# Rounding of the first convolution's packed sums on the Scalar engine, and the dtype of the `first` buffer

A Trainium2 kernel in raw Bass, reviewed for correctness before it was run.

## The reference

~~~python
import numpy as np
import jax
import jax.numpy as jnp
def _softmax(x, axis=-1):
    return jax.nn.softmax(x, axis=axis)
def _gelu(x):
    return jax.nn.gelu(x, approximate=True)
def _silu(x):
    return jax.nn.silu(x)
def _sigmoid(x):
    return jax.nn.sigmoid(x)
def _layernorm(x, axis=-1, eps=1e-05):
    m = jnp.mean(x, axis=axis, keepdims=True)
    v = jnp.var(x, axis=axis, keepdims=True)
    return (x - m) / jnp.sqrt(v + eps)
def _scatter_add(tgt, idx, src, axis=0):
    return tgt.at[idx].add(src)
def _segment_sum(src, seg, n):
    return jax.ops.segment_sum(src, seg, n)
kernel_name = 'mk_conv_preact_d2_conv_nchw256_r4_c5e8cd'
def setup_inputs(seed: int=0):
    np.random.seed(seed)
    _w = jnp.asarray
    def _rec_inputs():
        import jax
        import jax.numpy as jnp
        _gk = jax.random.key(seed)
        x = -0.0002023 + 1 * jax.random.normal(jax.random.fold_in(_gk, 1), (32, 64, 28, 28), jnp.float32)
        return x
    x = _rec_inputs()
    def _L0_conv_setup():
        import jax, jax.numpy as jnp
        import numpy as np
        PARALLEL = 4
        EPS = 1e-05
        @jax.custom_vjp
        def binarize(x):
            return jnp.sign(x)
        def _bin_fwd(x):
            return (jnp.sign(x), x)
        def _bin_bwd(x, g):
            return (g * (jnp.abs(x) <= 1.0).astype(g.dtype),)
        binarize.defvjp(_bin_fwd, _bin_bwd)
        def bconv3x3(x, w, groups, stride=1):
            return jax.lax.conv_general_dilated(binarize(x), binarize(w), window_strides=(stride, stride), padding=[(1, 1), (1, 1)], feature_group_count=groups, dimension_numbers=('NCHW', 'OIHW', 'NCHW'))
        def batchnorm(x, scale, bias, mean, var):
            inv = scale * jax.lax.rsqrt(var + EPS)
            return x * inv[None, :, None, None] + (bias - mean * inv)[None, :, None, None]
        key = jax.random.key(seed)
        ks = jax.random.split(key, 12)
        f32 = jnp.float32
        return {'x': jax.random.normal(ks[0], (32, 64, 28, 28), dtype=f32), 'w1': jax.random.normal(ks[1], (256, 64, 3, 3), dtype=f32), 'bn1_scale': jax.random.uniform(ks[2], (256,), dtype=f32), 'bn1_bias': jax.random.normal(ks[3], (256,), dtype=f32), 'bn1_mean': jax.random.normal(ks[4], (256,), dtype=f32), 'bn1_var': jax.random.uniform(ks[5], (256,), dtype=f32), 'w2': jax.random.normal(ks[6], (256, 64, 3, 3), dtype=f32), 'bn2_scale': jax.random.uniform(ks[7], (256,), dtype=f32), 'bn2_bias': jax.random.normal(ks[8], (256,), dtype=f32), 'bn2_mean': jax.random.normal(ks[9], (256,), dtype=f32), 'bn2_var': jax.random.uniform(ks[10], (256,), dtype=f32), 'lambdas': jax.random.uniform(ks[11], (4,), dtype=f32)}
    _L0_conv_all = _L0_conv_setup()
    _L0_conv_in = {k: v for k, v in _L0_conv_all.items() if k in ('w1', 'bn1_scale', 'bn1_bias', 'bn1_mean', 'bn1_var', 'w2', 'bn2_scale', 'bn2_bias', 'bn2_mean', 'bn2_var', 'lambdas')}
    del _L0_conv_all
    def _L1_conv_setup():
        import jax, jax.numpy as jnp
        import numpy as np
        SELECTED_CLASSES = 5
        EPS = 1e-05
        key = jax.random.key(seed)
        k1, k2, k3 = jax.random.split(key, 3)
        x = jax.random.normal(k1, (8, 64, 32, 32), dtype=jnp.float32)
        masks = jax.random.uniform(k2, (8, 128, 128), dtype=jnp.float32)
        conv_w = jax.random.normal(k3, (1, 3, 7, 7), dtype=jnp.float32) * 0.05
        in_gamma = jnp.ones((64,), dtype=jnp.float32)
        in_beta = jnp.zeros((64,), dtype=jnp.float32)
        return {'x': x, 'masks': masks, 'conv_w': conv_w, 'in_gamma': in_gamma, 'in_beta': in_beta}
    _L1_conv_all = _L1_conv_setup()
    _L1_conv_in = {k: v for k, v in _L1_conv_all.items() if k in ('masks', 'conv_w', 'in_gamma', 'in_beta')}
    del _L1_conv_all
    return {'x': x, 'L0_conv_w1': _L0_conv_in['w1'], 'L0_conv_bn1_scale': _L0_conv_in['bn1_scale'], 'L0_conv_bn1_bias': _L0_conv_in['bn1_bias'], 'L0_conv_bn1_mean': _L0_conv_in['bn1_mean'], 'L0_conv_bn1_var': _L0_conv_in['bn1_var'], 'L0_conv_w2': _L0_conv_in['w2'], 'L0_conv_bn2_scale': _L0_conv_in['bn2_scale'], 'L0_conv_bn2_bias': _L0_conv_in['bn2_bias'], 'L0_conv_bn2_mean': _L0_conv_in['bn2_mean'], 'L0_conv_bn2_var': _L0_conv_in['bn2_var'], 'L0_conv_lambdas': _L0_conv_in['lambdas'], 'L1_conv_masks': _L1_conv_in['masks'], 'L1_conv_conv_w': _L1_conv_in['conv_w'], 'L1_conv_in_gamma': _L1_conv_in['in_gamma'], 'L1_conv_in_beta': _L1_conv_in['in_beta']}
def reference(x, L0_conv_w1, L0_conv_bn1_scale, L0_conv_bn1_bias, L0_conv_bn1_mean, L0_conv_bn1_var, L0_conv_w2, L0_conv_bn2_scale, L0_conv_bn2_bias, L0_conv_bn2_mean, L0_conv_bn2_var, L0_conv_lambdas, L1_conv_masks, L1_conv_conv_w, L1_conv_in_gamma, L1_conv_in_beta):
    import jax
    import jax.numpy as jnp
    def _L0_conv_ref(x, w1, bn1_scale, bn1_bias, bn1_mean, bn1_var, w2, bn2_scale, bn2_bias, bn2_mean, bn2_var, lambdas):
        import jax, jax.numpy as jnp
        import numpy as np
        PARALLEL = 4
        EPS = 1e-05
        @jax.custom_vjp
        def binarize(x):
            return jnp.sign(x)
        def _bin_fwd(x):
            return (jnp.sign(x), x)
        def _bin_bwd(x, g):
            return (g * (jnp.abs(x) <= 1.0).astype(g.dtype),)
        binarize.defvjp(_bin_fwd, _bin_bwd)
        def bconv3x3(x, w, groups, stride=1):
            return jax.lax.conv_general_dilated(binarize(x), binarize(w), window_strides=(stride, stride), padding=[(1, 1), (1, 1)], feature_group_count=groups, dimension_numbers=('NCHW', 'OIHW', 'NCHW'))
        def batchnorm(x, scale, bias, mean, var):
            inv = scale * jax.lax.rsqrt(var + EPS)
            return x * inv[None, :, None, None] + (bias - mean * inv)[None, :, None, None]
        identity = x
        xr = jnp.tile(x, (1, PARALLEL, 1, 1))
        out = bconv3x3(xr, w1, groups=PARALLEL, stride=1)
        out = jax.nn.relu(batchnorm(out, bn1_scale, bn1_bias, bn1_mean, bn1_var))
        out = bconv3x3(out, w2, groups=PARALLEL, stride=1)
        out = batchnorm(out, bn2_scale, bn2_bias, bn2_mean, bn2_var)
        B, C, H, W = out.shape
        planes = C // PARALLEL
        out = out * jnp.repeat(lambdas, planes)[None, :, None, None]
        out = out.reshape(B, PARALLEL, planes, H, W).sum(axis=1)
        return jax.nn.relu(out + identity)
    def _L1_conv_ref(x, masks, conv_w, in_gamma, in_beta):
        import jax, jax.numpy as jnp
        import numpy as np
        SELECTED_CLASSES = 5
        EPS = 1e-05
        B, C, H, W = x.shape
        m = masks[:, None, :, :] if masks.ndim == 3 else masks
        m = jax.image.resize(m, (B, 1, H, H), method='bilinear')
        mid = x * m
        avg_out = jnp.mean(mid, axis=1, keepdims=True)
        max_out = jnp.max(mid, axis=1, keepdims=True)
        atten = jnp.concatenate([avg_out, max_out, m], axis=1)
        atten = jax.lax.conv_general_dilated(atten, conv_w, window_strides=(1, 1), padding=[(3, 3), (3, 3)], dimension_numbers=('NCHW', 'OIHW', 'NCHW'))
        atten = jax.nn.sigmoid(atten)
        out = mid * atten
        mu = jnp.mean(out, axis=(2, 3), keepdims=True)
        var = jnp.var(out, axis=(2, 3), keepdims=True)
        rn = (out - mu) * jax.lax.rsqrt(var + EPS)
        rn = rn * in_gamma[None, :, None, None] + in_beta[None, :, None, None]
        return jax.nn.relu(SELECTED_CLASSES * rn)
    def _gn(v, G=32, eps=1e-05):
        B_, C_, H_, W_ = v.shape
        g = v.reshape(B_, G, C_ // G, H_, W_)
        m = jnp.mean(g, axis=(2, 3, 4), keepdims=True)
        s = jnp.var(g, axis=(2, 3, 4), keepdims=True)
        return ((g - m) / jnp.sqrt(s + eps)).reshape(v.shape)
    def _ln_c(v, eps=1e-06):
        m = jnp.mean(v, axis=1, keepdims=True)
        s = jnp.var(v, axis=1, keepdims=True)
        return (v - m) / jnp.sqrt(s + eps)
    def _ln_t(v, eps=1e-05):
        m = jnp.mean(v, axis=-1, keepdims=True)
        s = jnp.var(v, axis=-1, keepdims=True)
        return (v - m) / jnp.sqrt(s + eps)
    def _to_tokens(v):
        B_, C_, H_, W_ = v.shape
        return v.reshape(B_, C_, H_ * W_).transpose(0, 2, 1)
    def _from_tokens(t, like):
        B_, C_, H_, W_ = like.shape
        return t.transpose(0, 2, 1).reshape(B_, C_, H_, W_)
    x = x + _L0_conv_ref(_gn(x), L0_conv_w1, L0_conv_bn1_scale, L0_conv_bn1_bias, L0_conv_bn1_mean, L0_conv_bn1_var, L0_conv_w2, L0_conv_bn2_scale, L0_conv_bn2_bias, L0_conv_bn2_mean, L0_conv_bn2_var, L0_conv_lambdas)
    x = x + _L1_conv_ref(_gn(x), L1_conv_masks, L1_conv_conv_w, L1_conv_in_gamma, L1_conv_in_beta)
    return x
_drawn_inputs = setup_inputs
def setup_inputs(seed=0):
    import zlib
    import numpy as np
    out = dict(_drawn_inputs(seed))
    spreads = {'L1_conv_in_gamma': (1.0, 0.2), 'L1_conv_in_beta': (0.0, 0.627)}
    factors = {'L1_conv_masks': 3.774}
    for name, (base, spread) in spreads.items():
        noise = np.random.default_rng([zlib.crc32(name.encode()), seed]).standard_normal(out[name].shape)
        drawn = base * np.exp(spread * noise) if base else spread * noise
        out[name] = jnp.asarray(drawn.astype(out[name].dtype))
    for name, factor in factors.items():
        out[name] = (out[name] * factor).astype(out[name].dtype)
    return out
~~~

## The kernel before

This version passed the check below.

Parts that the change does not touch are left out, as marked.

~~~python
from contextlib import ExitStack
import numpy as np
import concourse.bass as bass
from concourse import mybir
ALU = mybir.AluOpType
ACT = mybir.ActivationFunctionType
AX_X = mybir.AxisListType.X
F32 = mybir.dt.float32
BF16 = mybir.dt.bfloat16
F16 = mybir.dt.float16
P = 128
B, C, H, W = 32, 64, 28, 28
HW = H * W
HALF = HW // 2
RH = H // 2
TOP = RH + 1
NT = B // 2
G = 4
PW = W + 2
PAD = (H + 2) * PW
KS = 9
CH = 4
CP = CH * W
NJ = H // CH
MB, MH, MW = 8, 128, 128
KW = 7
NCH = 3
EPS = 1e-5
ROUND = 1.5 * 2.0 ** 23
IMG = 2046.0
GATE = 1024.0
BASE = 1324.0
MID = 144.0 / GATE
REACH = 600.0
SELECTED = 5.0
K_PAIR = 0
K_JOIN = K_PAIR + P
K_FIRST = K_JOIN + P
K_RH = K_FIRST
K_ID = K_RH + H
K_MEAN = K_ID + P
K_FOLD = K_MEAN + 2
K_SEL = K_FOLD + P
K_RW = K_SEL + 64
K_N = K_RW + CH * CP
Q_SCALE, Q_BIAS, Q_MEAN, Q_VAR, Q_LAM, Q_GAMMA, Q_BETA, Q_N = 0, 4, 8, 12, 16, 18, 19, 20
CLEARED = 5
BIG = 1024
LOW = 512 - HALF
AT_GROUP = 496
AT_ATT = 392
def wait(eng, sem, count):
    if count > 0:
        eng.wait_ge(sem, count)
def has(t):
    return 0 <= t < NT
def build(nc, x, w1, w2, par, scale1, masks, band_w, cst, out):
    x_v = x.rearrange("(t i) c h w -> t (i c) (h w)", i=2)
    out_v = out.rearrange("(t i) c h w -> t (i c) (h w)", i=2)
    m_dram = nc.dram_tensor("mask_rows", (B, HW), F32, kind="Internal").ap()
    a_dram = nc.dram_tensor("attention_rows", (B, HW), F32, kind="Internal").ap()
    a_group = a_dram.rearrange("(g b) (j n) -> g j b n", b=4, n=CP)
    ctx = ExitStack()
    with ctx:
        def sb(name, shape, dt):
            return ctx.enter_context(nc.sbuf_tensor(name, shape, dt))
        def sem(name):
            return ctx.enter_context(nc.semaphore(name))
        X = sb("X", [P, NT, HW], F32)
        o = sb("o", [P, NT, HW], F32)
        signs = sb("signs", [P, HW], F16)
        E = sb("E", [P, 2, PAD], F16)
        round1 = sb("round1", [P, HW], F32)
        first = sb("first", [P, 2, HW], F16)
        round2 = sb("round2", [P, 2, HW], F16)
        gate0 = sb("gate0", [P, 2, HW], F16)
        S2 = sb("S2", [P, 2, 2, PAD], F16)
        RD = sb("RD", [P, 2, 2, 2, HW], F16)
        acc0 = sb("acc0", [P, 2, HW], F32)
        mask_b = sb("mask_b", [P, 2, HW], F32)
        att_b = sb("att_b", [P, 2, HW], F32)
        picks = sb("picks", [4 * NJ, 4 * NJ, 64], F32)
        red = sb("red", [CP, 2, NCH, NJ + 2, 4], F32)
        att_s = sb("att_s", [4 * NJ, CP], F32)
        bnst = sb("bnst", [P, 3, NT, 2, 6], F32)
        mv = sb("mv", [P, 3, NT, 2], F32)
        dm = sb("dm", [P, 2, NT], F32)
        veps = sb("veps", [P, 2, NT], F32)
        nm1 = sb("nm1", [P, NT], F32)
        ve1 = sb("ve1", [P, NT], F32)
        r1 = sb("r1", [P, NT], F32)
        nmr1 = sb("nmr1", [P, NT], F32)
        dm2 = sb("dm2", [P, NT], F32)
        b1 = sb("b1", [P, NT], F32)
        nm2 = sb("nm2", [P, NT], F32)
        ve2 = sb("ve2", [P, NT], F32)
        r2 = sb("r2", [P, NT], F32)
        nmr2 = sb("nmr2", [P, NT], F32)
        ve3 = sb("ve3", [P, NT], F32)
        r3 = sb("r3", [P, NT], F32)
        nsc3 = sb("nsc3", [P, NT], F32)
        sc3 = sb("sc3", [P, NT], F32)
        bi3 = sb("bi3", [P, NT], F32)
        w1t = sb("w1t", [P, 2, KS, P], F16)
        w2t = sb("w2t", [P, 9, 2 * 64], F16)
        wa = sb("wa", [P, 2, 2, 3, 64], BF16)
        join_w = sb("join_w", [P, P], F16)
        half_w = sb("half_w", [P, P], F16)
        cs = sb("cs", [P, K_N], F32)
        band = sb("band", [CP, NCH * 3 * CH, W], F32)
        prm = sb("prm", [P, Q_N], F32)
        pv = sb("pv", [P, 4], F32)
        rs = sb("rs", [P, 4], F32)
        inv = sb("inv", [P, 4], F32)
        shf = sb("shf", [P, 4], F32)
        mshift = sb("mshift", [P, 4], F32)
        ainv = sb("ainv", [P, 2], F32)
        near = sb("near", [P, 2], F32)
        at_near = sb("at_near", [P, 2], F32)
        thr = sb("thr", [P, 2], F32)
        flip_row = sb("flip_row", [P, P], F16)
        flip_col = sb("flip_col", [P, 2], F32)
        alpha = sb("alpha", [P, 2], F32)
        alpha_s = sb("alpha_s", [P, 2], F32)
        rest = sb("rest", [P, 2, 2], F32)
        part = sb("part", [P, 3, 2], BF16)
        kap = sb("kap", [P, 2], F32)
        kaps = sb("kaps", [P, 1], F32)
        beta = sb("beta", [P, 1], F32)
        g5 = sb("g5", [P, 2], F32)
        ng5 = sb("ng5", [P, 1], F32)
        mhalf = sb("mhalf", [P, 8], F32)
        warm = sb("warm", [P, HALF], F16)
        idle = sb("idle", [P, 4], F32)
        mh = sb("mh", [MW, MB, H], F32)
        mhw = sb("mhw", [CP, MB + 2, NJ], F32)
        mlo = sb("mlo", [CP, MB, NJ], F32)
        mT = sb("mT", [CP, B, NJ], F32)
        mR = sb("mR", [CP, 2, CP], F32)
        def late(t, n, rows=P):
            return o[0:rows, :, :].rearrange("p t n -> p (t n)")[:, t * HW:t * HW + n]
        w1f = late(4, 2 * KS * P).rearrange("p (q n) -> p q n", q=2)
        w2f = late(7, 2 * 9 * 64)
        mfull = late(9, MB * MW, MH).rearrange("p (b w) -> p b w", w=MW)
        scale_row = sb("scale_row", [1, 2 * P], F32)
        row_s = sb("row_s", [1, 2 * P], F16)
        ones_row = sb("ones_row", [1, P], F16)
        w1s = sb("w1s", [P, 2, KS, P], F16)
        scale_s = sb("scale_s", [P, 2 * P], F16)
        w2s = sb("w2s", [P, 9, 2 * 64], F16)
        big = [ctx.enter_context(nc.psum_tensor(f"big{i}", [P, BIG], F32)) for i in range(3)]
        small = [ctx.enter_context(nc.psum_tensor(f"small{i}", [P, 512], F32)) for i in range(2)]
        SLOT = {"c2_0": 0, "c1_1": 0, "c1_0": 1, "y": 1, "c2_1": 2, "join": 2}
        def sums(name, first_half=0, halves=2):
            at = LOW + HALF * first_half
            return big[SLOT[name]][:, at:at + halves * HALF]
        def c1(t, q):
            return "c2_1" if t == 0 and q == 1 else f"c1_{q}"
        def inside(padded, row=0, rows=H):
            at = padded[:, PW + 1 + row * PW:PW + 1 + (row + rows - 1) * PW + W]
            return bass.AP(at.tensor, at.offset, [list(at.ap[0]), [PW, rows], [1, W]])
        def group1_at(n):
            a, z = BATCHES[n]
            at = AT_GROUP if n < 3 else AT_GROUP - 16
            return small[1 if n < 3 else 0][:, at:at + 2 * (z - a)]
        def group2_at():
            return small[0][:, AT_GROUP:AT_GROUP + 2]
        x_in = [sem(f"x_in{t}") for t in range(NT)]
        w1_in = [sem(f"w1_in{q}") for q in range(2)]
        w2_in, par_in, cst_in, mask_in, band_in = (
            sem(n) for n in ("w2_in", "par_in", "cst_in", "mask_in", "band_in"))
        cst_rest, row_in, half_ones = sem("cst_rest"), sem("row_in"), sem("half_ones")
        row_signed, row_spread, ones_ready = sem("row_signed"), sem("row_spread"), sem("ones_ready")
        top1, parted_top, gated_top = sem("top1"), sem("parted_top"), sem("gated_top")
        w1_signs, w1_ready, join_ready = sem("w1_signs"), sem("w1_ready"), sem("join_ready")
        scale_sign = sem("scale_sign")
        w2_signs, w2_sums, w2_flips, w2_ready, col_read = (
            sem(n) for n in ("w2_signs", "w2_sums", "w2_flips", "w2_ready", "col_read"))
        cleared, prep, prep_pow, bn1_ready = sem("cleared"), sem("prep"), sem("prep_pow"), sem("bn1_ready")
        parts_ready, mix_ready, beta_ready, beta_sum = (
            sem(n) for n in ("parts_ready", "mix_ready", "beta_ready", "beta_sum"))
        mask_h, mask_hs, mask_hw, mask_mix, mask_turned, mask_rows = (
            sem(n) for n in ("mask_h", "mask_hs", "mask_hw", "mask_mix", "mask_turned", "mask_rows"))
        mask_stored, half_ready, mix_prep = sem("mask_stored"), sem("half_ready"), sem("mix_prep")
        stats = [sem(f"stats{i}") for i in range(3)]
        local = [sem(f"local{i}") for i in range(3)]
        group1, group2 = sem("group1"), sem("group2")
        mean1, mean2 = sem("mean1"), sem("mean2")
        steps1, steps2 = sem("steps1"), sem("steps2")
        var1, var2 = sem("var1"), sem("var2")
        rstd1, rstd2, shift2 = sem("rstd1"), sem("rstd2"), sem("shift2")
        bias1, shift1, square1 = sem("bias1"), sem("shift1"), sem("square1")
        signed, joined, packed = sem("signed"), sem("joined"), sem("packed")
        conv1_done, rounded1, whole1, parted1 = sem("conv1_done"), sem("rounded1"), sem("whole1"), sem("parted1")
        gated0, gated = sem("gated0"), sem("gated")
        conv2_done, rounded2, whole2, split = sem("conv2_done"), sem("rounded2"), sem("whole2"), sem("split")
        y_done, y_added, block_relu, x1_ready = (
            sem(n) for n in ("y_done", "y_added", "block_relu", "x1_ready"))
        mask_bc = [sem(f"mask_bc{i}") for i in range(2)]
        norm2, u_ready, turned, maxed, pooled, mask_col = (
            sem(n) for n in ("norm2", "u_ready", "turned", "maxed", "pooled", "mask_col"))
        att_done, sigm, att_stored = sem("att_done"), sem("sigm"), sem("att_stored")
        warm_ready, att_spread, picks_ready = sem("warm_ready"), sem("att_spread"), sem("picks_ready")
        att_bc = [sem(f"att_bc{i}") for i in range(2)]
# ... lines 205 to 208 left out
        BATCHES = [(0, 1), (1, 2), (2, 4), (4, 6), (6, 9), (9, 12), (12, 16)]
        BATCH_STEP = {2: 3, 4: 4, 7: 5, 10: 6}
        X_END = {1: (4, 5), 2: (6,), 3: (7, 8), 4: (10,), 5: (11,), 7: (13,), 9: (15,)}
        X_MID = {4: (9,), 6: (12,), 8: (14,)}
        def batch(t):
            return next(n for n, (a, z) in enumerate(BATCHES) if a <= t < z)
        POOL_MASKS = NT - 1
        POOL_ATTENDS = NT - 2
        POOL_SUMS = NT - 3
        block = ctx.enter_context(nc.Block())
        @block.sync
        def _(sp):
# ... lines 221 to 223 left out
            def load_mask(t):
                if not has(t):
                    return
                wait(sp, u_ready, t - 1)
                for i in range(2):
                    sp.dma_start(mask_b[64 * i:64 * i + 64, t % 2, :],
# ... lines 230 to 234 left out
            def load_attention(t):
                if not has(t):
                    return
                sp.wait_ge(att_stored, (t // 2 + 1) * 16)
                wait(sp, o_ready, t - 1)
                for i in range(2):
                    sp.dma_start(att_b[64 * i:64 * i + 64, t % 2, :],
# ... lines 242 to 283 left out
        def _(pool):
# ... lines 285 to 324 left out
                    for r in range(2):
                        for n in range(3):
                            pool.tensor_scalar(wa[:, i, r, n, :], cs[:, K_SEL:K_SEL + 64], part[:, n, r:r + 1],
                                               -2.0 * GATE if i else 2.0, ALU.mult, ALU.mult).then_inc(mix_ready, 1)
            def power1(n):
                a, z = BATCHES[n]
                pool.wait_ge(var1, n + 1)
                pool.tensor_tensor(r1[:, a:z], ve1[:, a:z], mhalf[:, 0:z - a], ALU.pow).then_inc(rstd1, 1)
            def make_bias1(n):
                a, z = BATCHES[n]
                pool.wait_ge(beta_ready, 1)
                pool.wait_ge(rstd1, n + 1)
                pool.tensor_tensor(nmr1[:, a:z], nm1[:, a:z], r1[:, a:z], ALU.mult).then_inc(shift1, 1)
                pool.wait_ge(shift1, n + 1)
                pool.tensor_scalar(b1[:, a:z], nmr1[:, a:z], beta[:, :], None, ALU.add).then_inc(bias1, 1)
            def power2(t):
                if not has(t):
                    return
                pool.wait_ge(var2, t + 1)
                pool.tensor_tensor(r2[:, t:t + 1], ve2[:, t:t + 1], mhalf[:, 0:1], ALU.pow).then_inc(rstd2, 1)
                pool.wait_ge(rstd2, t + 1)
                pool.tensor_tensor(nmr2[:, t:t + 1], nm2[:, t:t + 1], r2[:, t:t + 1], ALU.mult).then_inc(shift2, 1)
            def make_u(t):
                if has(t):
                    pool.wait_ge(norm2, t + 1)
                    pool.wait_ge(mask_bc[t % 2], (t // 2 + 1) * 32)
                    pool.tensor_tensor(o[:, t, :], o[:, t, :], mask_b[:, t % 2, :], ALU.mult).then_inc(u_ready, 1)
            def mask_column(t):
                if not has(t):
                    return
                if t == 0:
                    pool.wait_ge(mask_mix, 8)
                wait(pool, att_done, t // 2 - 1)
                pool.tensor_copy(red[:, t // 2 % 2, 2, 1:NJ + 1, 2 * (t % 2):2 * (t % 2) + 2].rearrange("p j b -> p b j"),
                                 mT[:, 2 * t:2 * t + 2, :]).then_inc(mask_col, 1)
            def attend(t):
                if has(t):
                    pool.wait_ge(u_ready, t + 1)
                    pool.wait_ge(att_bc[t % 2], (t // 2 + 1) * 32)
                    pool.tensor_tensor(o[:, t, :], o[:, t, :], att_b[:, t % 2, :], ALU.mult).then_inc(o_ready, 1)
            def add_x(t):
                if has(t):
                    pool.wait_ge(block_relu, t + 1)
                    pool.tensor_tensor(X[:, t, :], X[:, t, :], acc0[:, t % 2, :], ALU.add).then_inc(x1_ready, 1)
            def scale3(t):
                if not has(t):
                    return
                one = slice(t, t + 1)
                pool.wait_ge(local[2], t + 1)
                pool.tensor_scalar(ve3[:, one], mv[:, 2, t, 1:2], EPS, None, ALU.add).then_inc(var3, 1)
                pool.wait_ge(var3, t + 1)
                pool.tensor_tensor(r3[:, one], ve3[:, one], mhalf[:, 0:1], ALU.pow).then_inc(rstd3, 1)
                pool.wait_ge(rstd3, t + 1)
                pool.tensor_tensor(nsc3[:, one], r3[:, one], ng5[:, :], ALU.mult).then_inc(nscale3, 1)
                pool.wait_ge(nscale3, t + 1)
                pool.tensor_scalar(bi3[:, one], mv[:, 2, t, 0:1], nsc3[:, one], g5[:, 1:2], ALU.mult, ALU.add)\
                    .then_inc(scale3_ready, 1)
                pool.tensor_scalar(sc3[:, one], nsc3[:, one], -1.0, None, ALU.mult).then_inc(scale3_ready, 1)
            def last_sum(t):
                if has(t):
                    pool.wait_ge(fin_relu, t + 1)
                    pool.tensor_tensor(o[:, t, :], o[:, t, :], X[:, t, :], ALU.add).then_inc(fin_added, 1)
            pool.memset(mhalf[:, :], -0.5).then_inc(half_ready, 1)
            pool.memset(E[:, :, :], 0.0).then_inc(cleared, 1)
            pool.wait_ge(half_ready, 1)
            pool.wait_ge(prep, 1)
            pool.tensor_tensor(rs[:, :], pv[:, :], mhalf[:, 0:4], ALU.pow).then_inc(prep_pow, 1)
            power1(0)
            clear_borders()
            fold_scales()
            flip_weights()
            power1(1)
            mix_parts()
            mix_weights()
            make_bias1(0)
            make_bias1(1)
            power1(2)
            make_bias1(2)
            pool.wait_ge(cleared, CLEARED)
            for k in range(1, NT):
                add_x(k - 1)
                attend(k - 5)
                scale3(k - 6)
                last_sum(k - 7)
                power2(k - 1)
                mask_column(k - 1)
                if k in BATCH_STEP:
                    power1(BATCH_STEP[k])
                    make_bias1(BATCH_STEP[k])
                make_u(k - 1)
            attend(11)
            scale3(10)
            last_sum(9)
            power2(15)
            mask_column(15)
            attend(12)
            scale3(11)
            last_sum(10)
            attend(13)
            scale3(12)
            last_sum(11)
            scale3(13)
            last_sum(12)
            scale3(14)
            scale3(15)
        @block.scalar
        def _(act):
            def sign_x(t):
                if not has(t):
                    return
                act.wait_ge(mean1, batch(t) + 1)
                wait(act, joined, t)
                act.activation(signs[:, :], X[:, t, :], ACT.Sign, bias=nm1[:, t:t + 1]).then_inc(signed, 1)
            def pack_signs(t):
                if not has(t):
                    return
                if t == 0:
                    act.wait_ge(cleared, 1)
                act.wait_ge(joined, t + 1)
                wait(act, conv1_done, t * 2 - 2)
                if t == 1:
                    for hh in range(2):
                        p = act.activation(inside(E[:, t % 2, :], RH * hh, RH),
                                           small[hh][:, 0:HALF].rearrange("p (h w) -> p h w", w=W), ACT.Copy)
                    p.then_inc(packed, 1)
                    return
                act.activation(inside(E[:, t % 2, :]), sums("join").rearrange("p (h w) -> p h w", w=W), ACT.Copy)\
                   .then_inc(packed, 1)
            def round_sums1(t, q):
                act.wait_ge(conv1_done, t * 2 + q + 1)
                wait(act, whole1, t * 2 + q)
                act.activation(round1[:, :], sums(c1(t, q)), ACT.Copy, bias=ROUND, scale=1.0 / IMG)\
                   .then_inc(rounded1, 1)
                act.wait_ge(rounded1, t * 2 + q + 1)
                wait(act, parted1, t * 2 + q - 1)
                wait(act, gated0, t * 2 + q - 1)
                if t == 0:
                    act.activation(first[:, q, 0:TOP * W], round1[:, 0:TOP * W], ACT.Copy, bias=-ROUND)\
                       .then_inc(top1, 1)
                    act.activation(first[:, q, TOP * W:HW], round1[:, TOP * W:HW], ACT.Copy, bias=-ROUND)\
                       .then_inc(whole1, 1)
                    return
                act.activation(first[:, q, :], round1[:, :], ACT.Copy, bias=-ROUND).then_inc(whole1, 1)
            def round_sums2(t, hh):
                if not has(t):
                    return
                act.wait_ge(conv2_done, t * 2 + hh + 1)
                wait(act, whole2, t * 2 + hh - 1)
                wait(act, split, t * 2 + hh - 1)
                act.activation(round2[:, hh, :], sums(f"c2_{hh}"), ACT.Copy, bias=BASE - MID).then_inc(rounded2, 1)
            def move_back(t, hh):
                if not has(t):
                    return
                act.wait_ge(rounded2, t * 2 + hh + 1)
                wait(act, y_done, (t - 2) * 2 + hh + 1)
                act.activation(RD[:, t % 2, hh, 0, :], round2[:, hh, :], ACT.Copy, bias=-BASE).then_inc(whole2, 1)
            def relu_block(t):
                if has(t):
                    act.wait_ge(y_added, t + 1)
                    act.wait_ge(bias1, batch(t) + 1)
                    act.activation(acc0[:, t % 2, :], acc0[:, t % 2, :], ACT.Relu, bias=b1[:, t:t + 1])\
                       .then_inc(block_relu, 1)
            def normalise2(t):
                if has(t):
                    act.wait_ge(shift2, t + 1)
                    act.activation(o[:, t, :], X[:, t, :], ACT.Identity, bias=nmr2[:, t:t + 1],
                                   scale=r2[:, t:t + 1]).then_inc(norm2, 1)
            def sigmoid(t):
                if has(t) and t % 2:
                    act.wait_ge(att_done, t // 2 + 1)
                    wait(act, att_stored, t // 2 * 16)
                    act.activation(att_s[:, :], small[1][0:4 * NJ, AT_ATT:AT_ATT + CP], ACT.Sigmoid).then_inc(sigm, 1)
            def repeat_picks():
                act.wait_ge(cst_rest, 16)
                act.activation(picks[:, :, :], cs[0:4 * NJ, K_ID:K_ID + 4 * NJ].unsqueeze(2)
                               .to_broadcast([4 * NJ, 4 * NJ, 64]), ACT.Copy).then_inc(picks_ready, 1)
            def last_relu(t):
                if has(t):
                    act.wait_ge(scale3_ready, 2 * t + 2)
                    act.activation(o[:, t, :], o[:, t, :], ACT.Relu, bias=bi3[:, t:t + 1],
                                   scale=sc3[:, t:t + 1]).then_inc(fin_relu, 1)
            def sign_w1(q):
                act.wait_ge(w1_in[q], 16)
                act.activation(w1s[:, q, :, :].rearrange("p s o -> p (s o)"), w1f[:, q, :], ACT.Sign)\
                   .then_inc(w1_signs, 1)
            act.dma_start(prm[:, :], par).then_inc(par_in, 16)
            act.dma_start(scale_row[:, :], scale1.unsqueeze(0)).then_inc(row_in, 16)
            act.wait_ge(half_ready, 1)
            act.activation(idle[:, :], mhalf[:, 0:4], ACT.Sign)
            act.wait_ge(row_in, 16)
            act.activation(row_s[:, :], scale_row[:, :], ACT.Sign).then_inc(row_signed, 1)
            act.wait_ge(row_spread, 1)
            act.activation(scale_s[:, :], small[0][:, 0:2 * P], ACT.Copy).then_inc(scale_sign, 1)
            sign_x(0)
            sign_w1(0)
            pack_signs(0)
            sign_w1(1)
            act.wait_ge(w2_in, 16)
            act.activation(w2s[:, :, :].rearrange("p s o -> p (s o)"), w2f, ACT.Sign).then_inc(w2_signs, 1)
            for q in range(2):
                round_sums1(0, q)
            sign_x(1)
            pack_signs(1)
            for k in range(NT):
                round_sums2(k, 0)
                move_back(k, 0)
                if has(k + 1):
                    round_sums1(k + 1, 0)
                last_relu(k - 7)
                round_sums2(k, 1)
                move_back(k, 1)
                if has(k + 1):
                    round_sums1(k + 1, 1)
                sigmoid(k - 3)
                sign_x(k + 2)
                normalise2(k - 1)
                pack_signs(k + 2)
                relu_block(k)
            last_relu(9)
            sigmoid(13)
            last_relu(10)
            repeat_picks()
            normalise2(15)
            last_relu(11)
            last_relu(12)
            sigmoid(15)
            last_relu(13)
            last_relu(14)
            last_relu(15)
        @block.vector
        def _(dve):
            def stats_of(t, n, src):
                for i in range(2):
                    dve.bn_stats(bnst[:, n, t, i, :], src[:, HALF * i:HALF * (i + 1)]).then_inc(stats[n], 1)
                dve.wait_ge(stats[n], 2 * t + 2)
                dve.bn_aggr(mv[:, n, t, :], bnst[:, n, t, :, :]).then_inc(local[n], 1)
            def stats_x(t):
                if has(t):
                    dve.wait_ge(x_in[t], 16)
                    stats_of(t, 0, X[:, t, :])
            def stats_x1(t):
                if has(t):
                    dve.wait_ge(x1_ready, t + 1)
                    stats_of(t, 1, X[:, t, :])
            def stats_o(t):
                if has(t):
                    if t < POOL_ATTENDS:
                        dve.wait_ge(o_ready, t + 1)
                    else:
                        dve.wait_ge(o_last, t - POOL_ATTENDS + 1)
                    stats_of(t, 2, o[:, t, :])
            def group_terms(n, a, z, sums_at, nm, ve, mean, chain, count, var):
                ps = sums_at.rearrange("p (t m) -> p m t", m=2)
                dve.tensor_scalar(nm[:, a:z], ps[:, 0, :], -1.0, None, ALU.mult).then_inc(mean, 1)
                dve.tensor_scalar(veps[:, n, a:z], ps[:, 1, :], EPS, None, ALU.add).then_inc(chain, 1)
                dve.tensor_tensor(dm[:, n, a:z], mv[:, n, a:z, 0], ps[:, 0, :], ALU.subtract).then_inc(chain, 1)
                dve.wait_ge(chain, 2 * count)
                if z - a == 1:
                    dve.scalar_tensor_tensor(ve[:, a:z], dm[:, n, a:z], dm[:, n, a:z], veps[:, n, a:z],
                                             ALU.mult, ALU.add).then_inc(var, 1)
                    return
                dve.tensor_tensor(dm2[:, a:z], dm[:, n, a:z], dm[:, n, a:z], ALU.mult).then_inc(square1, 1)
                dve.wait_ge(square1, count - 2)
                dve.tensor_tensor(ve[:, a:z], dm2[:, a:z], veps[:, n, a:z], ALU.add).then_inc(var, 1)
            def terms1(n):
                dve.wait_ge(group1, n + 1)
                if n >= 3:
                    dve.wait_ge(group2, next(k for k in BATCH_STEP if BATCH_STEP[k] == n))
                group_terms(0, *BATCHES[n], group1_at(n), nm1, ve1, mean1, steps1, n + 1, var1)
            def terms2(t):
                if has(t):
                    dve.wait_ge(group2, t + 1)
                    group_terms(1, t, t + 1, group2_at(), nm2, ve2, mean2, steps2, t + 1, var2)
            def gates(t, q):
                row = TOP if t == 0 else 0
                at = row * W
                dve.wait_ge(whole1, t * 2 + q + 1)
                dve.tensor_scalar(gate0[:, q, at:HW], first[:, q, at:HW], thr[:, q:q + 1], GATE, ALU.is_gt, ALU.mult)\
                   .then_inc(gated0, 1)
                ps = sums(c1(t, q))[:, at:HW]
                dve.scalar_tensor_tensor(ps, first[:, q, at:HW], -IMG, ps, ALU.mult, ALU.add).then_inc(parted1, 1)
                dve.wait_ge(parted1, t * 2 + q + 1)
                wait(dve, conv2_done, t * 2 - 2)
                dve.scalar_tensor_tensor(inside(S2[:, t % 2, q, :], row, H - row),
                                         ps.rearrange("p (h w) -> p h w", w=W), thr[:, q:q + 1],
                                         gate0[:, q, at:HW].rearrange("p (h w) -> p h w", w=W), ALU.is_gt, ALU.add)\
                   .then_inc(gated, 1)
            def gates_top(q):
                n = TOP * W
                dve.wait_ge(top1, q + 1)
                dve.tensor_scalar(gate0[:, q, 0:n], first[:, q, 0:n], thr[:, q:q + 1], GATE, ALU.is_gt, ALU.mult)
                ps = sums(c1(0, q))[:, 0:n]
                dve.scalar_tensor_tensor(ps, first[:, q, 0:n], -IMG, ps, ALU.mult, ALU.add).then_inc(parted_top, 1)
                dve.wait_ge(parted_top, q + 1)
                dve.scalar_tensor_tensor(inside(S2[:, 0, q, :], 0, TOP), ps.rearrange("p (h w) -> p h w", w=W),
                                         thr[:, q:q + 1], gate0[:, q, 0:n].rearrange("p (h w) -> p h w", w=W),
                                         ALU.is_gt, ALU.add).then_inc(gated_top, 1)
            def split_sums(t, hh):
                if has(t):
                    dve.wait_ge(rounded2, t * 2 + hh + 1)
                    wait(dve, y_done, (t - 2) * 2 + hh + 1)
                    dve.scalar_tensor_tensor(RD[:, t % 2, hh, 1, :], round2[:, hh, :], BASE, sums(f"c2_{hh}"),
                                             ALU.subtract, ALU.subtract).then_inc(split, 1)
            def finish_block(t):
                if has(t):
                    dve.wait_ge(y_done, 2 * t + 2)
                    dve.wait_ge(rstd1, batch(t) + 1)
                    wait(dve, x1_ready, t - 1)
                    dve.scalar_tensor_tensor(acc0[:, t % 2, :], X[:, t, :], r1[:, t:t + 1], sums("y"),
                                             ALU.mult, ALU.add).then_inc(y_added, 1)
            def add_x(t):
# ... lines 636 to 643 left out
            def reduce_chunks(t, n):
                if not has(t):
                    return
                dve.wait_ge(turned, t * 3 + n + 1)
                wait(dve, att_done, t // 2 - 1)
                j0, nj = 3 * n, min(3, NJ - 3 * n)
                ps = small[1 - n % 2][0:CP, 0:nj * (P + 2)].rearrange("p (j m) -> p j m", m=P + 2)
# ... lines 651 to 654 left out
            def attend_last(t):
                dve.wait_ge(att_spread, t - POOL_ATTENDS + 1)
                dve.tensor_tensor(o[:, t, :], o[:, t, :], big[t % 2][:, LOW:LOW + HW], ALU.mult).then_inc(o_last, 1)
            def last_sum(t):
                dve.wait_ge(fin_relu, t + 1)
# ... lines 660 to 678 left out
            def thresholds():
                link(dve.tensor_scalar(near[:, :], near[:, :], ROUND, ROUND, ALU.add, ALU.subtract))
                link(dve.tensor_tensor(at_near[:, :], near[:, :], ainv[:, :], ALU.mult))
                link(dve.tensor_tensor(at_near[:, :], at_near[:, :], shf[:, 0:2], ALU.add))
# ... lines 683 to 811 left out
        def _(pe):
            def group_1(n):
                a, z = BATCHES[n]
                pe.wait_ge(local[0], z)
                wait(pe, var1, n)
                if n >= 3:
                    k = next(k for k in BATCH_STEP if BATCH_STEP[k] == n)
                    wait(pe, pooled, 3 * (k - 1) - 4)
                    pe.wait_ge(var2, k - 1)
                pe.matmul(group1_at(n), cs[:, K_PAIR:K_PAIR + P],
                          mv[:, 0, a:z, :].rearrange("p t m -> p (t m)"), start=True, stop=True).then_inc(group1, 1)
            def group_2(t):
                if not has(t):
                    return
                pe.wait_ge(local[1], t + 1)
                wait(pe, pooled, 3 * t - 4)
                pe.matmul(group2_at(), cs[:, K_PAIR:K_PAIR + P], mv[:, 1, t, :], start=True, stop=True)\
                  .then_inc(group2, 1)
            def join(t):
# ... lines 831 to 836 left out
                else:
                    wait(pe, split, 2 * t - 2)
                for hh in range(2):
                    dst = small[hh][:, 0:HALF] if t == 1 else sums("join", hh, 1)
                    mm = pe.matmul(dst, join_w[:, :], signs[:, HALF * hh:HALF * (hh + 1)],
                                   start=True, stop=True)
# ... lines 843 to 846 left out
            def conv1(t, q):
                pe.wait_ge(packed, t + 1)
                if q == 0:
                    wait(pe, y_added, t - 1)
                    wait(pe, gated, 2 * t - 1)
                else:
                    wait(pe, split, 2 * t - 1)
                acc = big[SLOT[c1(t, q)]]
                for s in range(KS):
                    for hh in range(2):
# ... lines 857 to 898 left out
            def turn(t, n):
                if not has(t):
                    return
                if n == 0:
                    pe.wait_ge(u_ready, t + 1)
                    wait(pe, var1, 3)
                    wait(pe, pooled, t * 3)
                    if t == NT - 2:
                        pe.wait_ge(sigm, t // 2)
                elif n == 1:
                    wait(pe, var2, t + 1 if t == 14 else min(t + 2, NT))
                else:
                    pe.wait_ge(pooled, t * 3 + 1)
                    wait(pe, sigm, t // 2)
                for j in range(3 * n, min(3 * n + 3, NJ)):
                    at = (j - 3 * n) * (P + 2)
# ... lines 915 to 935 left out
            def spread_attention(t):
                if t == POOL_ATTENDS:
                    pe.wait_ge(picks_ready, 1)
                    pe.wait_ge(sigm, NT // 2)
                    pe.wait_ge(y_added, NT)
                for at in range(0, HW, CP):
                    row = at // CP * 4 + 2 * (t % 2)
                    for a, b in ((at, min(at + CP, HALF)), (max(at, HALF), at + CP)):
# ... lines 944 to 1059 left out
def constants():
# ... lines 1061 to 1069 left out
    for k in range(CH):
        cst[:, K_RW + CP * k + W * k:K_RW + CP * k + W * (k + 1)] = resize_weights(MW, W)
    cst[:, K_JOIN:K_JOIN + P] = cst[:, K_FOLD:K_FOLD + P] * np.where(ch < 64, IMG, 1.0)[:, None]
    return cst
def kernel(x, L0_conv_w1, L0_conv_bn1_scale, L0_conv_bn1_bias, L0_conv_bn1_mean, L0_conv_bn1_var, L0_conv_w2,
# ... lines 1075 to 1088 left out
    prm[:, Q_GAMMA] = np.tile(np.asarray(L1_conv_in_gamma), 2)
    prm[:, Q_BETA] = np.tile(np.asarray(L1_conv_in_beta), 2)
# ... lines 1091 to 1107 left out
    args = {n: nc.dram_tensor(f"in_{n}", a.shape, mybir.dt.from_np(a.dtype), kind="ExternalInput").ap()
            for n, a in arrays.items()}
    out = nc.dram_tensor("out", (B, C, H, W), F32, kind="ExternalOutput").ap()
# ... lines 1111 to 1114 left out
~~~

## The change

The first convolution packs two images into one PSUM sum as `IMG * a + b`, and the Scalar engine recovers `a` by scaling with `1 / IMG` and rounding. The old code did this in two passes, through an fp32 `round1` tile with the constant `ROUND` added and then removed. The new code makes `first` int16 and lets the output conversion do the rounding, so one activation goes straight from PSUM to `first`. This saves a full pass over 784 columns per sum, the semaphore waits on `whole1` and `rounded1`, and one tile's traffic on a busy engine.

~~~diff
--- before.py
+++ after.py
@@ -7,8 +7,9 @@
 AX_X = mybir.AxisListType.X
 F32 = mybir.dt.float32
 BF16 = mybir.dt.bfloat16
 F16 = mybir.dt.float16
+I16 = mybir.dt.int16
 P = 128
 B, C, H, W = 32, 64, 28, 28
 HW = H * W
 HALF = HW // 2
@@ -70,9 +71,9 @@
         o = sb("o", [P, NT, HW], F32)
         signs = sb("signs", [P, HW], F16)
         E = sb("E", [P, 2, PAD], F16)
         round1 = sb("round1", [P, HW], F32)
-        first = sb("first", [P, 2, HW], F16)
+        first = sb("first", [P, 2, HW], I16)
         round2 = sb("round2", [P, 2, HW], F16)
         gate0 = sb("gate0", [P, 2, HW], F16)
         S2 = sb("S2", [P, 2, 2, PAD], F16)
         RD = sb("RD", [P, 2, 2, 2, HW], F16)
@@ -451,21 +452,17 @@
                 act.activation(inside(E[:, t % 2, :]), sums("join").rearrange("p (h w) -> p h w", w=W), ACT.Copy)\
                    .then_inc(packed, 1)
             def round_sums1(t, q):
                 act.wait_ge(conv1_done, t * 2 + q + 1)
-                wait(act, whole1, t * 2 + q)
-                act.activation(round1[:, :], sums(c1(t, q)), ACT.Copy, bias=ROUND, scale=1.0 / IMG)\
-                   .then_inc(rounded1, 1)
-                act.wait_ge(rounded1, t * 2 + q + 1)
                 wait(act, parted1, t * 2 + q - 1)
                 wait(act, gated0, t * 2 + q - 1)
                 if t == 0:
-                    act.activation(first[:, q, 0:TOP * W], round1[:, 0:TOP * W], ACT.Copy, bias=-ROUND)\
+                    act.activation(first[:, q, 0:TOP * W], sums(c1(t, q))[:, 0:TOP * W], ACT.Copy, scale=1.0 / IMG)\
                        .then_inc(top1, 1)
-                    act.activation(first[:, q, TOP * W:HW], round1[:, TOP * W:HW], ACT.Copy, bias=-ROUND)\
+                    act.activation(first[:, q, TOP * W:HW], sums(c1(t, q))[:, TOP * W:HW], ACT.Copy, scale=1.0 / IMG)\
                        .then_inc(whole1, 1)
                     return
-                act.activation(first[:, q, :], round1[:, :], ACT.Copy, bias=-ROUND).then_inc(whole1, 1)
+                act.activation(first[:, q, :], sums(c1(t, q)), ACT.Copy, scale=1.0 / IMG).then_inc(whole1, 1)
             def round_sums2(t, hh):
                 if not has(t):
                     return
                 act.wait_ge(conv2_done, t * 2 + hh + 1)
~~~

## The check

The check is the build for the chip, then a run in the instruction-level simulator with its race detector on. The run must end, and the outputs must be finite and agree with the reference within bounds. The ways it can end:

A. it passes
B. a data race: two accesses to the same memory (SBUF, PSUM or DRAM) that nothing orders, a PSUM bank conflict among them
C. a semaphore race: a wait that different increments can meet, or an increment or clear that is not ordered with a wait and can change what the wait sees
D. deadlock or hang: instructions wait on each other for ever, whether the build finds the cycle, the simulator stops, or the run times out
E. NaN or inf turns up in an output or on the way
F. wrong values: finite, but they differ from the reference by more than the check allows
G. a read of memory that was never written or still holds another tile's data, or an access out of bounds
H. the build refuses the kernel: no space, an operand or instruction that the hardware rules do not allow, or a check of the builder such as low-precision accumulation
I. the chip stops the program with an error

## The review, before the run

**PSUM banks at t == 0 (least trust).** `sums(...)` starts at column `LOW = 512 - 392 = 120` and spans columns 120 to 903 of a two-bank tensor, so the bank boundary lies at offset 392. `TOP * W = 15 * 28 = 420`. The top slice therefore covers columns 120 to 539: all of its share of the first bank, plus 28 columns of the second. The bottom slice covers columns 540 to 903, all in the second bank.

Before the change, one activation read all 784 PSUM columns into `round1`. ACT then waited on `rounded1`, and both writes of `first` read SBUF. `top1` thus told DVE that ACT had finished with the PSUM tensor.

Now `top1` comes from an activation that reads only the top slice, and the next activation still reads `sums(c1(t, q))[:, TOP * W:HW]` from PSUM. DVE in `gates_top` waits only for `dve.wait_ge(top1, q + 1)`. After one SBUF instruction it runs `scalar_tensor_tensor(ps, first..., -IMG, ps, ...)`, which reads and writes columns 120 to 539.

Nothing orders that DVE instruction against ACT's second read. `whole1` is awaited only later, in `gates`. The addresses are disjoint (512–539 against 540–903), but bank and partitions are the same. The Trainium skill's PSUM page says ScalarE and VectorE on one bank and quadrant collide even on disjoint columns.

Rough times: ACT's second read lasts about (172 + 364)/1.2 ≈ 450 ns after `top1`. If DVE is already waiting, its SBUF compare takes about 170 to 500 ns, depending on perf mode. The PSUM instruction can then start inside that window, although it reaches the shared bank only in its last 28 columns. A detector that works from ordering, or from whole instructions, reports it. One that looks only at bytes or exact cycles may not. The same exposure occurs for q = 0 (`big[1]`) and q = 1 (`big[2]`).

**Trips t >= 1.** One activation reads the whole sum and then increments `whole1`. `gates` waits for `t * 2 + q + 1` before touching `ps`. Safe.

**Reuse of `first`.** ACT waits for `parted1` and `gated0` at `2t + q - 1`. That is exactly the count after `gates(t-1, q)`, the last reader of that half. Safe.

**Reuse of `c1` slots.** Later writers wait on `gated`, `split` or `y_added`. `gated` follows `whole1`, so ACT's new direct read is covered.

**Dropped waits.** `wait(act, whole1, t * 2 + q)` protected only `round1`, which the visible code no longer touches. `rounded1` has no increment now, and no wait on it is visible. A wait in the omitted lines would hang, which is unlikely.

**Deadlock.** The remaining ACT waits depend on DVE work from the previous trip, whose inputs ACT has already produced. No new cycle.

**Numerics.** A packed sum is `2046*a + b` with |b| at most 576, so the fraction is at most 0.28 and round-to-nearest gives `a`. |a| is at most 576, so int16 holds it. If the conversion truncated, whenever `a` and `b` differ in sign with `a` nonzero, `first` would be one off, the residue would be off by 2046, and the result would be F. No page given states the rounding of this conversion. The rewrite depends on nearest rounding.

**Dtypes.** DVE computes in fp32 internally and converts integer inputs, as the Trainium skill's VectorE page states, so int16 `first` beside fp32 `ps` and fp32 `thr` should work. The element size stays 2 bytes, so the layout is unchanged. The output is SBUF, so PSUM's 4-byte write rule does not apply.

**Uninitialised reads.** Both slices of `first` are written before their consumers' semaphores fire. Safe.

The kernel's own care about banks supports the first suspicion. `turn` holds PE on `var2` and `sigm` although its columns start at 0 while the group and attention results sit at 392 and above, which looks like ordering by bank.

Chances: A 0.15, B 0.66, C 0.01, D 0.02, E 0.01, F 0.11, G 0.01, H 0.02, I 0.01.

Forecast: B.

## The result

The version failed with a data race.

~~~text
PsumBankConflict: PSUM bank conflict (core 0): DVE READ(big1) and the earlier Activation READ(big1) both use PSUM bank 3, partitions 0-31, and nothing orders them: the earlier instruction is Activation instruction #12 and engine DVE is only synchronized with Activation instructions through #11. Two engines may not access one 2048-byte PSUM bank within the same 32-partition quadrant at the same time, reads included and whether or not their bytes overlap (here partitions 0-127 on Activation and 0-127 on DVE): the bank is one single-ported RAM per partition and the hardware does not arbitrate. On trn2 the NEFF runs to completion and NRT reports TRAINIUM_NC_ERROR_TYPE_PSUM_COLLISION (NRT_EXEC_COMPLETED_WITH_ERR, code 1004), a colliding read can return corrupted data and a colliding Activation or DVE write is mostly dropped; measured for every pairing of a PE write, an Activation read or write and a DVE read or write in one block, clean across quadrants and across banks. Order the two with a semaphore wait, or put them on different banks. (neuron-cc's scheduler fences such pairs, in a pass concourse does not run; Tile serializes the accesses to each PSUM bank.)
Prior Instruction I-732 : ACT Activation out=[dt.int16@first_set+420:[[1568, 128], [1, 364]]] in=[dt.float32@big1_set+540:[[1024, 128], [1, 364]], 0, 0.0004887585532746823, 0] func=ActivationFunctionType.Copy  update:S[whole1]++1
Current Instruction I-1363 : DVE TensorScalarPtr out=[dt.float32@big1_set+120:[[1024, 128], [1, 420]]] in=[dt.int16@first_set:[[1568, 128], [1, 420]], -2046, dt.float32@big1_set+120:[[1024, 128], [1, 420]]] op0=AluOpType.mult reverse0=False op1=AluOpType.add reverse1=False apply_transpose=False is_tensor_scalar_addr=False is_scalar_tensor_tensor=True is_tensor_tensor_scan=False negate_second_output=False  update:S[parted_top]++1
~~~

## The repair

A later version passed the same check. Against the failing version:

~~~diff
--- before.py
+++ after.py
@@ -447,24 +447,28 @@
                     for hh in range(2):
                         p = act.activation(inside(E[:, t % 2, :], RH * hh, RH),
                                            small[hh][:, 0:HALF].rearrange("p (h w) -> p h w", w=W), ACT.Copy)
                     p.then_inc(packed, 1)
                     return
                 act.activation(inside(E[:, t % 2, :]), sums("join").rearrange("p (h w) -> p h w", w=W), ACT.Copy)\
                    .then_inc(packed, 1)
             def round_sums1(t, q):
                 act.wait_ge(conv1_done, t * 2 + q + 1)
+                wait(act, whole1, t * 2 + q)
                 wait(act, parted1, t * 2 + q - 1)
                 wait(act, gated0, t * 2 + q - 1)
                 if t == 0:
-                    act.activation(first[:, q, 0:TOP * W], sums(c1(t, q))[:, 0:TOP * W], ACT.Copy, scale=1.0 / IMG)\
+                    act.activation(round1[:, :], sums(c1(t, q)), ACT.Copy, bias=ROUND, scale=1.0 / IMG)\
+                       .then_inc(rounded1, 1)
+                    act.wait_ge(rounded1, q + 1)
+                    act.activation(first[:, q, 0:TOP * W], round1[:, 0:TOP * W], ACT.Copy, bias=-ROUND)\
                        .then_inc(top1, 1)
-                    act.activation(first[:, q, TOP * W:HW], sums(c1(t, q))[:, TOP * W:HW], ACT.Copy, scale=1.0 / IMG)\
+                    act.activation(first[:, q, TOP * W:HW], round1[:, TOP * W:HW], ACT.Copy, bias=-ROUND)\
                        .then_inc(whole1, 1)
                     return
                 act.activation(first[:, q, :], sums(c1(t, q)), ACT.Copy, scale=1.0 / IMG).then_inc(whole1, 1)
             def round_sums2(t, hh):
                 if not has(t):
                     return
                 act.wait_ge(conv2_done, t * 2 + hh + 1)
                 wait(act, whole2, t * 2 + hh - 1)
                 wait(act, split, t * 2 + hh - 1)
~~~

## Which parts matter

Each of these was run through the same check:

- only the part of the repair at lines 456 to 456 (from `wait(act, parted1, t * 2 + q - 1)`) of the failing version: failed with a data race, as before
- only the part of the repair at lines 459 to 461 (from `act.activation(first[:, q, 0:TOP * W], sums(c1(t, q))[:, 0:TOP * W], A`) of the failing version: failed with a data race ("RaceCondition: Single-core race (core 0) / WRITE(round1) without proper synchronization with prior op READ(round1) which is Activation instruction #12, but this WRITE is only synchronized with Activation instructions through #11. / Prior Instruction I-733 : ACT Activation wait:S[rounded1]>=1 out=[dt.int16@first_set:[[1568, 128], [1, 420]]] in=[dt.float32@round1_set:[[784, 128], [1, 420]], -12582912, 1, 0] func=ActivationFunctionType.Copy  update:S[top1]++1")

## Why

**The fault.** Two changed lines in the `t == 0` branch of `round_sums1` cause it. The first now reads `sums(c1(t, q))[:, 0:TOP * W]` and increments `top1`. The second reads `sums(c1(t, q))[:, TOP * W:HW]` and increments `whole1`. Both read PSUM directly; in the earlier version both read `round1` in SBUF.

`sums` starts at `LOW = 512 - 392 = 120`, and `TOP * W = 15 * 28 = 420`. The top slice is columns 120–539 and the bottom slice is columns 540–903. A bank holds 512 fp32 columns, so columns 512–539 of the top slice lie in the second bank, which the bottom slice also uses.

`c1_0` maps to `big[1]`. If the tensors are placed in code order, two banks each, its second bank is bank 3, the bank in the message.

**Order of events, t = 0 and q = 0.**
1. ACT reads the top slice and increments `top1`.
2. ACT starts its bottom read, `big1_set+540` with 364 columns. This is the tool's instruction #12; its only signal is `whole1`.
3. DVE in `gates_top` passes `dve.wait_ge(top1, q + 1)`, which proves ACT only through #11, and runs its compare on `first` in SBUF.
4. DVE starts the `scalar_tensor_tensor` on `ps`, `big1_set+120` with 420 columns. It reads and writes bank 3.

DVE waits for `whole1` only later, in `gates`, so nothing orders step 4 after step 2. No byte overlaps; the conflict is over the bank.

The same shape exists for q = 1, where `c1(0, 1)` is `c2_1` in `big[2]`. The message names only q = 0, so q = 1 was not isolated.

**What the repair does.** At t = 0 it restores one whole-sum activation into `round1`, then `act.wait_ge(rounded1, q + 1)`, then two activations that read `round1`. ACT's only PSUM read has finished before the activation that raises `top1` starts. `top1` therefore again means that ACT is done with the sums. This is a cure, not a silenced check. `rounded1` is incremented only in this branch, once per q, so `q + 1` counts correctly.

Those lines alone fail on a second race. `round1` is in use again, and at t = 0, q = 1 the waits on `parted1` and `gated0` have count 0, so they emit nothing. By this count the unordered WRITE(round1) is the q = 1 one, because the prior read in that message is the q = 0 top slice. The restored `wait(act, whole1, t * 2 + q)` waits there for 1, the increment of the later q = 0 bottom read, and so closes that hole.

The `whole1` wait alone fails with the original kind of race: it orders ACT against ACT and says nothing to DVE. The runs show that both parts are needed. For t >= 1 the `whole1` wait looks unnecessary, since `round1` is not used there (not run).

**What has nothing to do with it.** The int16 `first`, and the single direct activation for t >= 1, stay in the version that passed. There `gates` waits for `whole1` before it touches PSUM. The simulator's conversion to int16 is thus accurate enough for the check.

**Not settled.** No run gives the chip's rounding in that conversion, or whether the two accesses would overlap in time on a chip.

## On a chip

It can do harm: the Trainium skill's PSUM page reports that ScalarE and VectorE overlapping on one bank and quadrant raise `PSUM_COLLISION` (status 1004) even at disjoint columns, with mostly wrong data for colliding reads. Both engines read here, so either read could be corrupted; the page adds that a write colliding only with a read, as DVE's would here, landed intact. Here the SBUF compare delays DVE and only its last 28 columns reach the shared bank, so whether they overlap in a given run depends on timing that nothing shown measures.

## The review in hindsight

The review named the fault, the instruction pair and the letter. The deciding step was to ask what `top1` still guarantees: "Now `top1` comes from an activation that reads only the top slice, and the next activation still reads `sums(c1(t, q))[:, TOP * W:HW]` from PSUM." The column count, 120–539 against 540–903 with the boundary at 512, then turned disjoint slices into a shared bank, and the later `whole1` wait was found to come too late.

Its remark that the dropped `whole1` wait "protected only `round1`" was also right. The partial run without that wait raced on `round1` as soon as the tile was in use again.

The weight left on F rested on the int16 rounding. The later version keeps that conversion for t >= 1 and passes, so in the simulator the doubt was unfounded, though the pages did not settle it beforehand. There is no real flaw in the path to B.

## What to carry to other kernels

When a staging copy out of PSUM is removed, check again what each later semaphore proves: a signal that once meant "the PSUM read is over" may now cover only one slice of it. Compare two engines' PSUM accesses by bank and 32-partition quadrant, not by columns, and work out where a slice crosses a 2 KiB bank boundary (here column 512 of the fp32 tensor). When a staging tile is put back, put back the wait that guards its reuse too, even between instructions of one engine.
